# A change to a kernel

A Trainium2 kernel in raw Bass. Each change is traced through the code before it is run; then its result is given, and at the end why.

## The inputs

From the reference program:

~~~python
kernel_name = 'mk_flamingo_gated_d2_seqx_r4_c130c2'
~~~

The reference program's inputs, by name, type and shape:

~~~text
x: float32 [2, 512, 256]
ctx_1024: float32 [2, 1024, 256]
fside_1x1xSxS2_0: float32 [1, 1, 512, 1024]
mask_BxSxS2_bf1: bool [2, 512, 1024]
g_xattn: float32 [2]
g_ffn: float32 [2]
L0_xattn_wq: float32 [256, 256]
L0_xattn_bq: float32 [256]
L0_xattn_wk: float32 [256, 256]
L0_xattn_bk: float32 [256]
L0_xattn_wv: float32 [256, 256]
L0_xattn_bv: float32 [256]
L0_xattn_wo: float32 [256, 256]
L0_xattn_bo: float32 [256]
L0_ffn_ternary_weight: int32 [256, 256]
L0_ffn_bias: float32 [256]
L0_ffn_act_scale: float32 []
L1_xattn_Wq: float32 [1024, 256]
L1_xattn_Wk: float32 [1024, 256]
L1_xattn_Wv: float32 [1024, 256]
L1_xattn_Wp: float32 [256, 1024]
L1_ffn_gate_w: float32 [1024, 256]
L1_ffn_up_w: float32 [1024, 256]
L1_ffn_down_w: float32 [256, 1024]
L1_ffn_s_in: float32 [1]
L1_ffn_s_in_down: float32 [1]
~~~

## The kernel

This version passes the check below. Parts that the changes do not touch are left out, as marked.

~~~python
from contextlib import ExitStack
import concourse.bass as bass
from concourse import mybir
ALU = mybir.AluOpType
ACT = mybir.ActivationFunctionType
AX = mybir.AxisListType
F32 = mybir.dt.float32
F32R = mybir.dt.float32r
BF16 = mybir.dt.bfloat16
FP8 = mybir.dt.float8e4
U8 = mybir.dt.uint8
U32 = mybir.dt.uint32
I32 = mybir.dt.int32
RMAX = bass.bass_isa.ReduceOp.max
P = 128
B, SQ, SK, D = 2, 512, 1024, 256
DC = D // P
NQT = B * SQ // P
NKT = B * SK // P
QT = SQ // P
KC = SK // P
UT = 4
FF = 1024
BLK = 16
EPS = 1e-5
MASKED = -(2.0 ** 100)
ROUND = 1.5 * 2.0 ** 23
GRID = 1.5 * 2.0 ** 22
QB = 127.0
FP4_MAX, FP8_MAX = 6.0, 448.0
ACC_E4 = 128.0
MIN_E4 = 2.0 ** -9
class Layer:
    def __init__(self, name, groups, heads, qscale, bias, passes):
        self.name, self.groups, self.heads = name, groups, heads
# ... lines 36 to 41 left out
        self.phases = B * groups
# ... lines 43 to 51 left out
        self.by_dve = self.units
# ... lines 53 to 69 left out
    def used(self, phase, what=None, last=False):
        n = 0 if what is None else self.order[last].index(what) + 1
        return 5 + phase * (self.by_act + self.by_dve) + n
    def taken(self, phase, what=None, last=False):
        n = 0 if what is None else sum(x[0] != "Y" for x in self.order[last][:self.order[last].index(what) + 1])
        return 5 + phase * self.by_act + n
    def projected(self, phase, what):
        if is_static(phase, 0):
            return PROJECTIONS.index(what) + 1
        return self.taken(phase - 1, what)
def is_static(v, n):
    return isinstance(v, int) and v == n
PROJECTIONS = [("K", 0), ("K", 1), ("Q", 0), ("V", 0), ("V", 1)]
L0 = Layer("l0", 4, 4, 0.25, True, 1)
L1 = Layer("l1", 8, 2, 0.0625, False, 2)
def build(nc, x, ctx, fside, mask, gates, w_l0, wo_l0, b_qk, b_v, b_o, w_tern, b_ffn, act_scale,
          w_l1, wo_l1, gate_w, up_w, down_w, s_in, s_in_down, ident, out):
    ident_in = ident
    with ExitStack() as st:
        def sb(name, shape, dt=F32):
            return st.enter_context(nc.sbuf_tensor(name, shape, dt))
        sems = {}
        def sem(name):
            sems[name] = st.enter_context(nc.semaphore(name))
            return sems[name]
        ident = sb("ident", [P, P])
        ident_bf = sb("ident_bf", [P, P], BF16)
        ones = sb("ones", [P, 64])
        x_sb = sb("x_sb", [P, NQT, D])
        sc = sb("scalars", [P, 16])
        stats = sb("stats", [P, NQT, 6])
# ... lines 101 to 107 left out
        tg = sb("tg", [P, 4])
        big = ExitStack()
        def ab(name, shape, dt=F32):
            return big.enter_context(nc.sbuf_tensor(name, shape, dt))
        probsT = ab("probsT", [P, 2, KC * UT * P])
# ... lines 113 to 116 left out
        with nc.sbuf_tensor("stage", [P, 6144], F32) as stage:
# ... lines 118 to 136 left out
        xn = probsT[:, 0, 0:NQT * D].rearrange("p (t d) -> p t d", d=D)
# ... lines 138 to 143 left out
        def pt_tile(L, t, half):
            j = t % UT
            pt = probsT[:, (t // UT) % 2, :].rearrange("p (c h q) -> p c h q", c=KC, h=L.heads)
            at = (j // L.heads) * P
            return pt[:, half * 4:half * 4 + 4, j % L.heads, at:at + P]
        ff = ExitStack()
        def fb(name, shape, dt=F32):
            return ff.enter_context(nc.sbuf_tensor(name, shape, dt))
        fb("below", [P, 2, KC * UT * P])
        w_raw = fb("w_raw", [P, 3, 2 * FF])
        a_t = fb("a_t", [P, 2 * FF])
        m_t = fb("m_t", [P, 2 * FF])
        s_t = fb("s_t", [P, 2 * FF])
        q_t = fb("q_t", [P, 2 * FF])
        quant = fb("quant", [P, 2 * FF], BF16)
        guT = fb("guT", [P, 2, DC, FF], BF16)
        dnT = fb("dnT", [P, FF // P, D], BF16)
        xqT = fb("xqT", [P, DC, B * SQ], BF16)
        blk = fb("blk", [P, 6, P])
        blk8 = fb("blk8", [P, 2, P], FP8)
        hT = fb("hT", [P, 2, FF // P, P], BF16)
        sig = fb("sig", [P, 2, FF])
        hid = fb("hid", [P, 2, FF])
        wabs = fb("wabs", [P, 3])
        wmax = fb("wmax", [P, 3])
        gsc = fb("gsc", [P, 4, 3])
        ff.close()
        ps = [st.enter_context(nc.psum_tensor(n, s, F32)) for n, s in (
            ("ps_s", [P, 2, SK]), ("ps_t", [P, 2, 512]), ("ps_o", [P, 512]), ("ps_j", [P, 512]))]
        ps_s, ps_t, ps_o, ps_j = ps
        names = ("const x ctx mask small ones identbf tanh var sd xn turn turn_d turn_a mb0 mb1 dve "
                 "fside xint y0 y0_out wraw wabs gmax quant up silu hid down final out "
                 "hT scal poolw").split()
        G = {n: st.enter_context(nc.semaphore("s_" + n)) for n in names}
        S = {L.name: {n: st.enter_context(nc.semaphore(f"{L.name}_{n}")) for n in (
# ... lines 179 to 195 left out
        FRONT_CTX, FRONT_X, FFN0_X, L1_X, FF_W, FF_X = 0, 8, 12, 16, 20, 32
        def turn_taken(k):
            if k < FF_W:
                return (G["turn_d"], k // 2 + 1) if k % 2 == 0 else (G["turn_a"], k // 2 + 1)
            return G["turn_a"], FF_W // 2 + k - FF_W + 1
        @block.sync
        def _(sp):
# ... lines 203 to 205 left out
            def weights(L, dst, src, g, what):
                sp.dma_start(dst[:, :], src[bass.ds(g, 1), :, :].rearrange("a p n -> (a p) n")
                             ).then_inc(S[L.name][what], 16)
# ... lines 209 to 211 left out
            for dst, src in ((tg[:, :], gates.partition_broadcast(P)),
# ... lines 213 to 217 left out
                             (sc[:, 2:3], s_in_down.partition_broadcast(P)),
                             (tern, w_tern.rearrange("(c p) o -> p c o", p=P))):
                sp.dma_start(dst, src).then_inc(G["small"], 16)
            def stack(L, b, nxt):
                s, w = S[L.name], L.width
                if not is_static(nxt, 0):
                    sp.wait_ge(s["scores"], L.tiles * (nxt - 1) + 1)
                for part in range(2):
                    cols = slice(part * 512, (part + 1) * 512)
                    sp.wait_ge(s["split"], 3 * nxt + part + 1)
                    for h in range(L.heads):
                        for half, row, k in L.k_slots:
                            sp.dma_start(k_stack[row:row + w, b, h * L.passes + k, cols].bitcast(F32),
                                         halves[h * w:h * w + w, half, cols].bitcast(F32)
                                         ).then_inc(s["stack"], 16)
                sp.wait_ge(s["split"], 3 * nxt + 3)
                for h in range(L.heads):
                    for half, row in L.q_slots:
                        sp.dma_start(q_stack[row:row + w, b, h, :].bitcast(F32),
                                     halves[h * w:h * w + w, half, SK:].bitcast(F32)
                                     ).then_inc(s["stack"], 16)
            def attention(L, src, src_out):
                s = S[L.name]
                def pair(g, last):
                    stack(L, 1, 2 * g + 1)
                    if not last:
                        sp.wait_ge(s["use"], L.used(2 * g, ("V", 1)))
                        weights(L, w_in, src, g + 1, "w")
                        stack(L, 0, 2 * g + 2)
                        sp.wait_ge(s["use"], L.used(2 * g + 1, ("Y", L.units - 1)))
                        weights(L, w_out, src_out, g + 1, "wo")
                stack(L, 0, 0)
                if L is L0:
                    sp.wait_ge(G["mb0"], QT)
                    sp.wait_ge(G["mb1"], QT)
                with sp.Fori(0, L.groups - 1) as g:
                    pair(g, False)
                pair(L.groups - 1, True)
            attention(L0, w_l0, wo_l0)
            sp.wait_ge(S["l0"]["max"], L0.tiles * L0.phases)
            sp.dma_start(bias_sb[:, :, :], fside.rearrange("a b (t p) k -> p (a b t) k", p=P)
                         ).then_inc(G["fside"], 16)
            sp.wait_ge(S["l0"]["out_d"], L0.by_dve * L0.phases + 1)
            weights(L1, w_in, w_l1, 0, "w")
            weights(L1, w_out, wo_l1, 0, "wo")
            attention(L1, w_l1, wo_l1)
            sp.wait_ge(S["l1"]["out_d"], L1.by_dve * L1.phases + 1)
            for i, wd in enumerate((gate_w, up_w, down_w)):
                n = wd.shape[0] // P
                sp.dma_start(w_raw[:, i, :].rearrange("p (t n) -> p t n", t=n),
                             wd.rearrange("(t p) n -> p t n", p=P)).then_inc(G["wraw"], 16)
            o = out.rearrange("b (t p) d -> p (b t) d", p=P)
            for i in range(NQT):
                sp.wait_ge(G["final"], i + 1)
                sp.dma_start(o[:, i, :], x_sb[:, i, :]).then_inc(G["out"], 16)
            sp.wait_ge(G["out"], 16 * NQT)
        @block.gpsimd
        def _(pool):
            pool.memset(ones[:, :], 1.0).then_inc(G["ones"], 1)
            pool.wait_ge(G["const"], 16)
            pool.tensor_copy(ident_bf[:, :], ident[:, :]).then_inc(G["identbf"], 1)
            def split(L, nxt, c):
                s = S[L.name]
                cols = slice(c * SQ, (c + 1) * SQ)
                if not is_static(nxt, 0):
                    pool.wait_ge(s["stack"], 16 * L.stack_dmas * nxt)
                pool.wait_ge(s["out_a"], L.projected(nxt, PROJECTIONS[c]))
                pool.tensor_tensor(halves[:, 1, cols], raw[:, c, :], halves[:, 0, cols].bitcast(F32),
                                   ALU.subtract).then_inc(s["split"], 1)
            def spread(L, ph, u, last):
                s = S[L.name]
                pool.wait_ge(s["rec"], ph * L.units + u + 2)
                pool.wait_ge(s["use"], L.used(ph, ("R", u - 1), last) if u else L.used(ph))
                pool.tensor_tensor(
                    diag[:, :].rearrange("p (t n) -> p t n", n=P),
                    ident[:, :].unsqueeze(1).to_broadcast([P, UT, P]),
                    rec[:, u % 2, :].unsqueeze(2).to_broadcast([P, UT, P]), ALU.mult).then_inc(s["diag"], 1)
            def attention(L):
                s = S[L.name]
                pool.sem_inc(s["diag"], 2)
                for c in range(3):
                    split(L, 0, c)
                if L is L0:
                    pool.wait_ge(G["mask"], 16)
                    for t in range(QT, 2 * QT):
                        pool.tensor_scalar(mask_bias[:, t, :], mask_u8[:, t, :], -MASKED, MASKED,
                                           ALU.mult, ALU.add).then_inc(G["mb1"], 1)
                def phase(ph, last):
                    if not last:
                        for c in range(3):
                            split(L, ph + 1, c)
                    for u in range(L.units):
                        spread(L, ph, u, last)
                with pool.Fori(0, L.groups - 1) as g:
                    phase(2 * g, False)
                    phase(2 * g + 1, False)
                phase(2 * L.groups - 2, False)
                phase(2 * L.groups - 1, True)
            attention(L0)
            attention(L1)
            pool.wait_ge(G["wabs"], 3)
            pool.partition_all_reduce(wmax[:, :], wabs[:, :], P, RMAX).then_inc(G["gmax"], 1)
        @block.tensor
        def _(pe):
            def turn(first, n, pieces, dt, wait):
                for i in range(n):
                    k = first + i
                    if k >= 2:
                        pe.wait_ge(*turn_taken(k - 2))
                    wait(i)
                    bank = ps_t[:, k % 2, :]
                    if dt is BF16:
                        bank = bank.bitcast(BF16)
                    for q, piece in enumerate(pieces(i)):
                        mm = pe.transpose(bank[:, q * P:(q + 1) * P], piece,
                                          (ident_bf if dt is BF16 else ident)[:, :])
                    mm.then_inc(G["turn"], 1)
            def rows_first(src, per):
                return lambda i: [src[:, 4 * (i % per) + q, (i // per) * P:(i // per + 1) * P]
                                  for q in range(4)]
# ... lines 338 to 460 left out
            for i in range(NQT):
                if i >= 2:
                    pe.wait_ge(G["y0_out"], i - 1)
                for c in range(DC):
                    mm = pe.matmul(ps_s[:, i % 2, 0:D], x_intT[:, c, i * P:(i + 1) * P], w_ffn0[:, c, :],
                                   start=(c == 0), stop=(c == DC - 1))
                mm.then_inc(G["y0"], 1)
            turn(L1_X, 4, rows_first(xn, 2), F32, lambda i: pe.wait_ge(G["xn"], 2 * NQT + 4 * (i % 2) + 4))
            pe.wait_ge(*turn_taken(FF_W - 2))
            pe.wait_ge(*turn_taken(FF_W - 1))
            attention(L1)
            by_in = quant[:, :].rearrange("p (t n) -> p t n", n=D)
            by_ff = quant[:, :].rearrange("p (t n) -> p t n", n=FF)
            def weight_pieces(i):
                m, j = i // 4, i % 4
                if m < 2:
                    return [by_in[:, 4 * (j % 2) + q, (j // 2) * P:(j // 2 + 1) * P] for q in range(4)]
                return [by_ff[:, q % 2, (2 * j + q // 2) * P:(2 * j + q // 2 + 1) * P] for q in range(4)]
            turn(FF_W, 12, weight_pieces, BF16, lambda i: pe.wait_ge(G["quant"], i // 4 + 1))
            turn(FF_X, 4, rows_first(by_in, 2), BF16, lambda i: pe.wait_ge(G["quant"], 4))
            pe.wait_ge(*turn_taken(FF_X + 3))
            def up(i):
                for j in range(2):
                    if i:
                        pe.wait_ge(G["hid" if j else "silu"], i)
                    for half in range(2):
                        for c in range(DC):
                            mm = pe.matmul(ps_s[:, j, half * 512:(half + 1) * 512],
                                           xqT[:, c, i * P:(i + 1) * P],
                                           guT[:, j, c, half * 512:(half + 1) * 512],
                                           start=(c == 0), stop=(c == DC - 1))
                    mm.then_inc(G["up"], 1)
            def down(i):
                pe.wait_ge(G["quant"], 5 + i)
                if i >= 2:
                    pe.wait_ge(G["hT"], i - 1)
                bank = ps_t[:, i % 2, :].bitcast(BF16)
                for c in range(FF // P):
                    mm = pe.transpose(bank[:, c * P:(c + 1) * P], by_ff[:, i % 2, c * P:(c + 1) * P],
                                      ident_bf[:, :])
                mm.then_inc(G["turn"], 1)
                pe.wait_ge(G["hT"], i + 1)
                if i:
                    pe.wait_ge(G["final"], i)
                for c in range(FF // P):
                    mm = pe.matmul(ps_o[:, 0:D], hT[:, i % 2, c, :], dnT[:, c, :],
                                   start=(c == 0), stop=(c == FF // P - 1))
                mm.then_inc(G["down"], 1)
            up(0)
            for i in range(NQT):
                if i + 1 < NQT:
                    up(i + 1)
                down(i)
        @block.scalar
        def _(act):
            def turn_out(first, n, dst):
                for i in range(n):
                    k = first + i
                    if turn_taken(k)[0] is G["turn_a"]:
                        act.wait_ge(G["turn"], k + 1)
                        o, bank = dst(i, ps_t[:, k % 2, :])
                        act.activation(o, bank, ACT.Copy).then_inc(G["turn_a"], 1)
            def attention(L):
                s = S[L.name]
                def exp(t, n, unit, wait):
                    act.wait_ge(s["max"], n + 1)
                    if wait:
                        act.wait_ge(s["rec"], unit)
                    j = t % UT
                    j = (j % L.heads) * L.qtiles + j // L.heads
                    act.activation(probs[:, t % 4, :], probs[:, t % 4, :], ACT.Exp, scale=-1.0,
                                   bias=negmax[:, t % 4:t % 4 + 1],
                                   accum_out=den[:, (t // UT) % 2, j:j + 1]).then_inc(s["probs"], 1)
# ... lines 534 to 559 left out
                def phase(g, b, last):
                    ph = 2 * g + b
                    for t, after in enumerate(L.steps[last]):
                        n = ph * L.tiles + t
                        if t + 2 < L.tiles:
                            exp(t + 2, n + 2, ph * L.units + (t + 2) // UT, (t + 2) % UT == 0)
                        elif not last:
                            exp(t + 2 - L.tiles, n + 2, (ph + 1) * L.units, t + 2 == L.tiles)
                        act.wait_ge(s["turned"], 8 + 2 * n + 2)
                        act.wait_ge(s["pv"], ph * L.units + t // UT + 1)
                        act.activation(pt_tile(L, t, 1), ps_t[:, 1, :].rearrange("p (c q) -> p c q", q=P),
                                       ACT.Copy).then_inc(s["copied_a"], 1)
                        for what in after:
                            if what[0] == "Y":
                                continue
                            act.wait_ge(s["use"], L.used(ph, what, last))
                            if what[0] == "R":
                                act.wait_ge(s["attn"], ph * L.units + what[1] + 1)
                                act.activation(rsum[:, 0:L.qw], ps_j[:, 0:L.qw],
                                               ACT.Copy).then_inc(s["out_a"], 1)
                            else:
                                take(what, g + b, 1 - b, ph + 1)
# ... lines 582 to 586 left out
            def layernorm():
                act.wait_ge(G["var"], ln[0] + 1)
                act.activation(rstd[:, 1, :], rstd[:, 0, :], ACT.Sqrt).then_inc(G["sd"], 1)
                ln[0] += 1
# ... lines 591 to 605 left out
            def weight_out(i, bank):
                m, j = i // 4, i % 4
                bank = bank.bitcast(BF16)[:, 0:512]
                if m < 2:
                    return guT[:, m, j // 2, (j % 2) * 512:(j % 2 + 1) * 512], bank
                return dnT[:, 2 * j:2 * j + 2, :].rearrange("p c n -> p (c n)"), bank
            turn_out(FF_W, 12, weight_out)
            turn_out(FF_X, 4, lambda i, bank: (xqT[:, i // 2, (i % 2) * 512:(i % 2 + 1) * 512],
                                               bank.bitcast(BF16)[:, 0:512]))
            def silu(i):
                act.wait_ge(G["up"], 2 * i + 1)
                if i >= 2:
                    act.wait_ge(G["hid"], i - 1)
                act.activation(sig[:, i % 2, :], ps_s[:, 0, :], ACT.Silu,
                               scale=gsc[:, 3, 0:1]).then_inc(G["silu"], 1)
            silu(0)
            for i in range(NQT):
                if i + 1 < NQT:
                    silu(i + 1)
                act.wait_ge(G["turn"], FF_X + 4 + i + 1)
                if i >= 2:
                    act.wait_ge(G["down"], i - 1)
                act.activation(hT[:, i % 2, :, :].rearrange("p c n -> p (c n)"),
                               ps_t[:, i % 2, :].bitcast(BF16), ACT.Copy).then_inc(G["hT"], 1)
        @block.vector
        def _(dve):
            count = [0]
            def then(ins):
                count[0] += 1
                ins.then_inc(G["dve"], 1)
                dve.wait_ge(G["dve"], count[0])
            def turn_out(first, n, dst):
                for i in range(n):
                    k = first + i
                    if turn_taken(k)[0] is G["turn_d"]:
                        dve.wait_ge(G["turn"], k + 1)
                        o, bank = dst(i, ps_t[:, k % 2, :])
                        dve.tensor_copy(o, bank).then_inc(G["turn_d"], 1)
            lns = [0]
            def layernorm():
                for i in range(NQT):
                    last = dve.bn_stats(stats[:, i, :], x_sb[:, i, :])
                then(last)
                for i in range(NQT):
                    last = dve.bn_aggr(mv[:, i, :], stats[:, i, :])
                then(last)
                dve.tensor_scalar(rstd[:, 0, :], mv[:, :, 1], EPS, None, ALU.add).then_inc(G["var"], 1)
                lns[0] += 1
                dve.wait_ge(G["sd"], lns[0])
                then(dve.reciprocal(rstd[:, 2, :], rstd[:, 1, :]))
                then(dve.tensor_tensor(rstd[:, 3, :], rstd[:, 2, :], rstd[:, 2, :], ALU.mult))
                then(dve.tensor_tensor(rstd[:, 3, :], rstd[:, 3, :], rstd[:, 0, :], ALU.mult))
                then(dve.tensor_scalar(rstd[:, 3, :], rstd[:, 3, :], -0.5, 1.5, ALU.mult, ALU.add))
                then(dve.tensor_tensor(rstd[:, 4, :], rstd[:, 3, :], rstd[:, 2, :], ALU.mult))
                for i in range(NQT):
                    dve.tensor_scalar(xn[:, i, :], x_sb[:, i, :], mv[:, i, 0:1], rstd[:, 4, i:i + 1],
                                      ALU.subtract, ALU.mult).then_inc(G["xn"], 1)
            def attention(L, gate):
                s = S[L.name]
                for name in ("rec", "copied_d", "attn", "out_d"):
                    dve.sem_inc(s[name], 1)
                def maxima(b, t, n):
                    dve.wait_ge(s["scores"], n + 2)
                    dve.wait_ge(s["turned"], 8 + 2 * (n - 3))
                    dve.nop(nofuse=True)
                    qc = t // L.heads
                    bias = mask_bias[:, b * QT + qc, :] if L is L0 else bias_sb[:, qc, :]
                    dve.tensor_tensor_reduce(out=probs[:, t % 4, :], in0=ps_s[:, t % 2, :], in1=bias,
                                             scale=-1.0, scalar=3.0e38, op0=ALU.add, op1=ALU.min,
                                             accum_out=negmax[:, t % 4:t % 4 + 1]).then_inc(s["max"], 1)
                def sums(ph, u, n):
                    dve.wait_ge(s["probs"], n + 1)
                    dve.wait_ge(s["diag"], ph * L.units + u + 1)
                    dve.reciprocal(rec[:, u % 2, :], den[:, u % 2, :]).then_inc(s["rec"], 1)
# ... lines 680 to 690 left out
                def residual(b, ph, u, last):
                    dve.wait_ge(s["use"], L.used(ph, ("Y", u), last))
                    dve.wait_ge(s["out_d"], L.by_dve * ph + u + 1)
                    for i in range(L.qtiles):
                        xt = x_sb[:, b * QT + u * L.qtiles + i, :]
                        ins = dve.scalar_tensor_tensor(out=xt, in0=ps_j[:, i * D:(i + 1) * D], scalar=gate,
                                                       in1=xt, op0=ALU.mult, op1=ALU.add)
                    ins.then_inc(s["out_d"], 1)
                maxima(0, 0, 0)
                maxima(0, 1, 1)
                def phase(g, b, last):
                    ph = 2 * g + b
                    for t, after in enumerate(L.steps[last]):
                        n = ph * L.tiles + t
                        if t + 2 < L.tiles:
                            maxima(b, t + 2, n + 2)
                        elif not last:
                            maxima(1 - b, t + 2 - L.tiles, n + 2)
                        dve.wait_ge(s["turned"], 8 + 2 * n + 1)
                        dve.wait_ge(s["pv"], ph * L.units + t // UT + 1)
                        dve.tensor_copy(pt_tile(L, t, 0), ps_t[:, 0, :].rearrange("p (c q) -> p c q", q=P)
                                        ).then_inc(s["copied_d"], 1)
                        u = t // UT
                        if t % UT == 1 and u > 0:
                            normalise(g, b, ph, u - 1, last)
                        if t % UT == UT - 1:
                            sums(ph, u, n)
                            if u == L.units - 1:
                                normalise(g, b, ph, u, last)
                        for what in after:
                            if what[0] == "Y":
                                residual(b, ph, what[1], last)
                with dve.Fori(0, L.groups - 1) as g:
                    phase(g, 0, False)
                    phase(g, 1, False)
                phase(L.groups - 1, 0, False)
                phase(L.groups - 1, 1, True)
                dve.wait_ge(s["out_d"], L.by_dve * L.phases + 1)
            dve.wait_ge(G["x"], 16)
            layernorm()
# ... lines 731 to 742 left out
                ins = dve.scalar_tensor_tensor(out=x_sb[:, i, :], in0=bo_sb[:, :], scalar=tg[:, 0:1],
                                               in1=x_sb[:, i, :], op0=ALU.mult, op1=ALU.add)
            then(ins)
            dve.wait_ge(G["mb0"], QT)
            dve.wait_ge(G["mb1"], QT)
            attention(L0, tg[:, 0:1])
            layernorm()
# ... lines 750 to 761 left out
            for i in range(NQT):
# ... lines 763 to 766 left out
                ins.then_inc(G["y0_out"], 1)
                dve.wait_ge(G["y0_out"], i + 1)
                ins = dve.scalar_tensor_tensor(out=x_sb[:, i, :], in0=y_tmp[:, i % 2, :], scalar=tg[:, 2:3],
                                               in1=x_sb[:, i, :], op0=ALU.mult, op1=ALU.add)
            then(ins)
            layernorm()
            turn_out(L1_X, 4, lambda i, bank: (xnT[:, i // 2, (i % 2) * 512:(i % 2 + 1) * 512], bank))
            dve.wait_ge(G["fside"], 16)
            attention(L1, tg[:, 1:2])
            layernorm()
            dve.wait_ge(G["wraw"], 48)
            for m in range(3):
                dve.tensor_reduce(wabs[:, m:m + 1], w_raw[:, m, :], AX.X, ALU.max,
                                  apply_absolute_value=True).then_inc(G["wabs"], 1)
            dve.wait_ge(G["gmax"], 1)
            nudge = 1.0 + 2.0 ** -22
            then(dve.reciprocal(gsc[:, 1, :], wmax[:, :]))
            then(dve.tensor_scalar(gsc[:, 0, :], gsc[:, 1, :], FP8_MAX * FP4_MAX, None, ALU.mult))
            dve.tensor_scalar(gsc[:, 1, :], gsc[:, 0, :], 1.0 / FP4_MAX, None, ALU.mult)
            dve.tensor_scalar(gsc[:, 2, :], gsc[:, 0, :], nudge, None, ALU.mult)
            dve.tensor_scalar(sc[:, 3:5], sc[:, 1:3], 1.0 / FP4_MAX, None, ALU.mult)
            dve.tensor_scalar(sc[:, 5:7], sc[:, 1:3], nudge, None, ALU.mult)
            dve.tensor_scalar(gsc[:, 3, 0:2], gsc[:, 0, 0:2], sc[:, 1:2], None, ALU.mult)
            then(dve.tensor_scalar(gsc[:, 3, 2:3], gsc[:, 0, 2:3], sc[:, 2:3], None, ALU.mult))
            then(dve.reciprocal(gsc[:, 3, :], gsc[:, 3, :]))
            then(dve.tensor_scalar(sc[:, 11:12], gsc[:, 3, 2:3], tg[:, 3:4], None, ALU.mult))
            def fp4(src, n, scale6, scale_up, dst):
                nb = n // BLK
                def blocks(v):
                    return v.rearrange("p (b e) -> p b e", e=BLK)
                def spread(v):
                    return v.unsqueeze(2).to_broadcast([P, nb, BLK])
                r = [blk[:, i, 0:nb] for i in range(6)]
                then(dve.tensor_reduce(r[0], blocks(src), AX.X, ALU.max, apply_absolute_value=True))
                then(dve.tensor_scalar(r[1], r[0], scale6, FP8_MAX, ALU.mult, ALU.min))
                dve.tensor_scalar(blk8[:, 0, 0:nb], r[1], ACC_E4, None, ALU.min, saturate=False)
                then(dve.tensor_scalar(blk8[:, 1, 0:nb], r[1], ACC_E4, 0.5, ALU.max, ALU.mult,
                                       saturate=False))
                then(dve.scalar_tensor_tensor(out=r[2], in0=blk8[:, 1, 0:nb], scalar=2.0,
                                              in1=blk8[:, 0, 0:nb], op0=ALU.mult, op1=ALU.add))
                dve.tensor_scalar(r[3], r[2], -ACC_E4, None, ALU.add)
                then(dve.tensor_scalar(r[4], r[2], -ACC_E4, MIN_E4, ALU.add, ALU.max))
                then(dve.reciprocal(r[5], r[4]))
                then(dve.tensor_scalar(r[5], r[5], scale_up, None, ALU.mult))
                a, m, t, q = (v[:, 0:n] for v in (a_t, m_t, s_t, q_t))
                then(dve.tensor_tensor(blocks(a), blocks(src), spread(r[5]), ALU.mult))
                then(dve.tensor_scalar(m.bitcast(U32), a.bitcast(U32), 0x7F800000, None, ALU.bitwise_and))
                then(dve.tensor_scalar(m, m, 1.0, None, ALU.max))
                then(dve.scalar_tensor_tensor(out=t, in0=m, scalar=GRID, in1=a, op0=ALU.mult, op1=ALU.add))
                then(dve.scalar_tensor_tensor(out=q, in0=m, scalar=-GRID, in1=t, op0=ALU.mult, op1=ALU.add))
                then(dve.tensor_scalar(q, q, FP4_MAX, -FP4_MAX, ALU.min, ALU.max))
                return dve.tensor_tensor(blocks(dst), blocks(q), spread(r[3]), ALU.mult)
            for m in range(3):
                if m:
                    dve.wait_ge(G["turn"], FF_W + 4 * m)
                fp4(w_raw[:, m, :], 2 * FF, gsc[:, 1, m:m + 1], gsc[:, 2, m:m + 1],
                    quant[:, :]).then_inc(G["quant"], 1)
            dve.wait_ge(G["turn"], FF_W + 12)
            fp4(xn.rearrange("p t d -> p (t d)"), 2 * FF, sc[:, 3:4], sc[:, 5:6],
                quant[:, :]).then_inc(G["quant"], 1)
            dve.wait_ge(G["turn"], FF_X + 4)
            def residual(i):
                dve.wait_ge(G["down"], i + 1)
                dve.scalar_tensor_tensor(out=x_sb[:, i, :], in0=ps_o[:, 0:D], scalar=sc[:, 11:12],
                                         in1=x_sb[:, i, :], op0=ALU.mult, op1=ALU.add
                                         ).then_inc(G["final"], 1)
            for i in range(NQT):
                dve.wait_ge(G["up"], 2 * i + 2)
# ... lines 835 to 846 left out
def kernel(**inputs):
# ... lines 848 to 851 left out
    def rows_in(w, groups, heads):
        width = P // heads
        d = w.shape[0] // (groups * heads)
        out = np.zeros((groups, heads, width) + w.shape[1:], w.dtype)
        out[:, :, :d] = w.reshape((groups, heads, d) + w.shape[1:])
        return out.reshape((groups, P) + w.shape[1:])
    def in_weights(ws, L):
        g = [rows_in(w, L.groups, L.heads).transpose(0, 2, 1).reshape(L.groups, DC, P, P) for w in ws]
        return np.ascontiguousarray(np.stack(g, 1).transpose(0, 3, 1, 2, 4)).reshape(L.groups, P, -1)
    arrays = {
        "x": v["x"], "ctx": v["ctx_1024"], "fside": v["fside_1x1xSxS2_0"],
        "mask": v["mask_BxSxS2_bf1"].view(np.uint8),
        "gates": np.concatenate([v["g_xattn"], v["g_ffn"]]),
# ... lines 865 to 873 left out
        "act_scale": v["L0_ffn_act_scale"].reshape(1),
        "w_l1": in_weights([v["L1_xattn_Wq"], v["L1_xattn_Wk"], v["L1_xattn_Wv"]], L1),
        "wo_l1": rows_in(np.ascontiguousarray(v["L1_xattn_Wp"].T), L1.groups, L1.heads),
        "gate_w": v["L1_ffn_gate_w"], "up_w": v["L1_ffn_up_w"], "down_w": v["L1_ffn_down_w"],
        "s_in": v["L1_ffn_s_in"], "s_in_down": v["L1_ffn_s_in_down"],
        "ident": np.eye(P, dtype=np.float32),
    }
    nc = bacc.Bacc("TRN2", target_bir_lowering=False, num_devices=1)
    args = {}
    for name in list(arrays):
        arrays[name + "_dram"] = a = np.ascontiguousarray(arrays.pop(name))
        args[name] = nc.dram_tensor(name + "_dram", a.shape, mybir.dt.from_np(a.dtype), kind="ExternalInput").ap()
    out = nc.dram_tensor("out", v["x"].shape, F32, kind="ExternalOutput").ap()
# ... lines 887 to 890 left out
~~~

## The check

Each version is built for the chip and then run in the instruction-level simulator with its race detector on. The run must end, and the outputs must be finite and agree with the reference within bounds. A version can fail by a data race, a semaphore race, a deadlock, NaN or inf, wrong values, a read of memory that it has not written, or a refusal by the build. The simulator fills memory that was never written with NaN and refuses most reads of bytes that still belong to an earlier tile.

## Change 1, to the kernel above

~~~diff
--- before.py
+++ after.py
@@ -22,6 +22,9 @@
 UT = 4
 FF = 1024
 BLK = 16
+SLICE = 512
+NSL = 3 * D * FF // (P * SLICE)
+SLICE_STEPS = 14
 EPS = 1e-5
 MASKED = -(2.0 ** 100)
 ROUND = 1.5 * 2.0 ** 23
@@ -83,7 +86,7 @@
 L0 = Layer("l0", 4, 4, 0.25, True, 1)
 L1 = Layer("l1", 8, 2, 0.0625, False, 2)
 def build(nc, x, ctx, fside, mask, gates, w_l0, wo_l0, b_qk, b_v, b_o, w_tern, b_ffn, act_scale,
-          w_l1, wo_l1, gate_w, up_w, down_w, s_in, s_in_down, ident, out):
+          w_l1, wo_l1, w_ff, s_in, s_in_down, ident, out):
     ident_in = ident
     with ExitStack() as st:
         def sb(name, shape, dt=F32):
@@ -94,6 +97,18 @@
             return sems[name]
         ident = sb("ident", [P, P])
         ident_bf = sb("ident_bf", [P, P], BF16)
+        w_fp4 = sb("w_fp4", [P, NSL, SLICE], BF16)
+        w_abs_in = w_fp4[:, :, :].rearrange("p s n -> p (s n)").bitcast(F32).rearrange(
+            "p (s n) -> p s n", n=SLICE)
+        w_slice = sb("w_slice", [P, SLICE])
+        wa, wm, wt = (sb(n, [P, SLICE]) for n in ("wa", "wm", "wt"))
+        wblk = sb("wblk", [P, 6, SLICE // BLK])
+        wblk8 = sb("wblk8", [P, 2, SLICE // BLK], FP8)
+        wabs = sb("wabs", [P, NSL])
+        wmax_p = sb("wmax_p", [P, 3])
+        wmax = sb("wmax", [P, 3])
+        gsc = sb("gsc", [P, 4, 3])
+        gslice = sb("gslice", [P, 2, 3, NSL // 3])
         ones = sb("ones", [P, 64])
         x_sb = sb("x_sb", [P, NQT, D])
         sc = sb("scalars", [P, 16])
@@ -150,7 +165,6 @@
         def fb(name, shape, dt=F32):
             return ff.enter_context(nc.sbuf_tensor(name, shape, dt))
         fb("below", [P, 2, KC * UT * P])
-        w_raw = fb("w_raw", [P, 3, 2 * FF])
         a_t = fb("a_t", [P, 2 * FF])
         m_t = fb("m_t", [P, 2 * FF])
         s_t = fb("s_t", [P, 2 * FF])
@@ -164,15 +178,12 @@
         hT = fb("hT", [P, 2, FF // P, P], BF16)
         sig = fb("sig", [P, 2, FF])
         hid = fb("hid", [P, 2, FF])
-        wabs = fb("wabs", [P, 3])
-        wmax = fb("wmax", [P, 3])
-        gsc = fb("gsc", [P, 4, 3])
         ff.close()
         ps = [st.enter_context(nc.psum_tensor(n, s, F32)) for n, s in (
             ("ps_s", [P, 2, SK]), ("ps_t", [P, 2, 512]), ("ps_o", [P, 512]), ("ps_j", [P, 512]))]
         ps_s, ps_t, ps_o, ps_j = ps
         names = ("const x ctx mask small ones identbf tanh var sd xn turn turn_d turn_a mb0 mb1 dve "
-                 "fside xint y0 y0_out wraw wabs gmax quant up silu hid down final out "
+                 "fside xint y0 y0_out wraw wabs wslice wfp4 gmax quant up silu hid down final out "
                  "hT scal poolw").split()
         G = {n: st.enter_context(nc.semaphore("s_" + n)) for n in names}
         S = {L.name: {n: st.enter_context(nc.semaphore(f"{L.name}_{n}")) for n in (
@@ -218,6 +229,16 @@
                              (sc[:, 2:3], s_in_down.partition_broadcast(P)),
                              (tern, w_tern.rearrange("(c p) o -> p c o", p=P))):
                 sp.dma_start(dst, src).then_inc(G["small"], 16)
+            for half in range(2):
+                if half:
+                    sp.wait_ge(G["wabs"], 1)
+                sp.dma_start(w_abs_in, w_ff[:, half * NSL // 2:(half + 1) * NSL // 2, :]
+                             ).then_inc(G["wraw"], 16)
+            def load_slice(i):
+                if not is_static(i, 0):
+                    sp.wait_ge(G["wfp4"], SLICE_STEPS * (i - 1) + 8)
+                sp.dma_start(w_slice[:, :], w_ff[:, bass.ds(i, 1), :].rearrange("p a n -> p (a n)")
+                             ).then_inc(G["wslice"], 16)
             def stack(L, b, nxt):
                 s, w = S[L.name], L.width
                 if not is_static(nxt, 0):
@@ -238,20 +259,32 @@
                                      ).then_inc(s["stack"], 16)
             def attention(L, src, src_out):
                 s = S[L.name]
-                def pair(g, last):
+                def pair(g, last, slices=0):
                     stack(L, 1, 2 * g + 1)
+                    if slices > 0:
+                        load_slice(2 * g + 1)
                     if not last:
                         sp.wait_ge(s["use"], L.used(2 * g, ("V", 1)))
                         weights(L, w_in, src, g + 1, "w")
                         stack(L, 0, 2 * g + 2)
+                        if slices > 1:
+                            load_slice(2 * g + 2)
                         sp.wait_ge(s["use"], L.used(2 * g + 1, ("Y", L.units - 1)))
                         weights(L, w_out, src_out, g + 1, "wo")
                 stack(L, 0, 0)
                 if L is L0:
                     sp.wait_ge(G["mb0"], QT)
                     sp.wait_ge(G["mb1"], QT)
-                with sp.Fori(0, L.groups - 1) as g:
-                    pair(g, False)
+                if L is L0:
+                    with sp.Fori(0, L.groups - 1) as g:
+                        pair(g, False)
+                else:
+                    load_slice(0)
+                    with sp.Fori(0, NSL // 2 - 1) as g:
+                        pair(g, False, 2)
+                    pair(NSL // 2 - 1, False, 1)
+                    for g in range(NSL // 2, L.groups - 1):
+                        pair(g, False)
                 pair(L.groups - 1, True)
             attention(L0, w_l0, wo_l0)
             sp.wait_ge(S["l0"]["max"], L0.tiles * L0.phases)
@@ -261,11 +294,6 @@
             weights(L1, w_in, w_l1, 0, "w")
             weights(L1, w_out, wo_l1, 0, "wo")
             attention(L1, w_l1, wo_l1)
-            sp.wait_ge(S["l1"]["out_d"], L1.by_dve * L1.phases + 1)
-            for i, wd in enumerate((gate_w, up_w, down_w)):
-                n = wd.shape[0] // P
-                sp.dma_start(w_raw[:, i, :].rearrange("p (t n) -> p t n", t=n),
-                             wd.rearrange("(t p) n -> p t n", p=P)).then_inc(G["wraw"], 16)
             o = out.rearrange("b (t p) d -> p (b t) d", p=P)
             for i in range(NQT):
                 sp.wait_ge(G["final"], i + 1)
@@ -314,9 +342,9 @@
                 phase(2 * L.groups - 2, False)
                 phase(2 * L.groups - 1, True)
             attention(L0)
+            pool.wait_ge(G["wabs"], 3)
+            pool.partition_all_reduce(wmax[:, :], wmax_p[:, :], P, RMAX).then_inc(G["gmax"], 1)
             attention(L1)
-            pool.wait_ge(G["wabs"], 3)
-            pool.partition_all_reduce(wmax[:, :], wabs[:, :], P, RMAX).then_inc(G["gmax"], 1)
         @block.tensor
         def _(pe):
             def turn(first, n, pieces, dt, wait):
@@ -469,16 +497,17 @@
             pe.wait_ge(*turn_taken(FF_W - 2))
             pe.wait_ge(*turn_taken(FF_W - 1))
             attention(L1)
+            w_in_rows = w_fp4[:, 0:2 * NSL // 3, :].rearrange("p s (t n) -> p (s t) n", n=D)
+            w_ff_rows = w_fp4[:, 2 * NSL // 3:, :].rearrange("p (t s) n -> p t (s n)", t=2)
             by_in = quant[:, :].rearrange("p (t n) -> p t n", n=D)
             by_ff = quant[:, :].rearrange("p (t n) -> p t n", n=FF)
             def weight_pieces(i):
                 m, j = i // 4, i % 4
                 if m < 2:
-                    return [by_in[:, 4 * (j % 2) + q, (j // 2) * P:(j // 2 + 1) * P] for q in range(4)]
-                return [by_ff[:, q % 2, (2 * j + q // 2) * P:(2 * j + q // 2 + 1) * P] for q in range(4)]
-            turn(FF_W, 12, weight_pieces, BF16, lambda i: pe.wait_ge(G["quant"], i // 4 + 1))
-            turn(FF_X, 4, rows_first(by_in, 2), BF16, lambda i: pe.wait_ge(G["quant"], 4))
-            pe.wait_ge(*turn_taken(FF_X + 3))
+                    return [w_in_rows[:, 8 * m + 4 * (j % 2) + q, (j // 2) * P:(j // 2 + 1) * P] for q in range(4)]
+                return [w_ff_rows[:, q % 2, (2 * j + q // 2) * P:(2 * j + q // 2 + 1) * P] for q in range(4)]
+            pe.wait_ge(S["l1"]["out_d"], L1.by_dve * L1.phases + 1)
+            turn(FF_W, 12, weight_pieces, BF16, lambda i: pe.wait_ge(G["wfp4"], SLICE_STEPS * NSL))
             def up(i):
                 for j in range(2):
                     if i:
@@ -491,7 +520,7 @@
                                            start=(c == 0), stop=(c == DC - 1))
                     mm.then_inc(G["up"], 1)
             def down(i):
-                pe.wait_ge(G["quant"], 5 + i)
+                pe.wait_ge(G["quant"], 3 + i)
                 if i >= 2:
                     pe.wait_ge(G["hT"], i - 1)
                 bank = ps_t[:, i % 2, :].bitcast(BF16)
@@ -506,7 +535,13 @@
                     mm = pe.matmul(ps_o[:, 0:D], hT[:, i % 2, c, :], dnT[:, c, :],
                                    start=(c == 0), stop=(c == FF // P - 1))
                 mm.then_inc(G["down"], 1)
+            def turn_x(half):
+                turn(FF_X + 2 * half, 2, lambda c: [by_in[:, 4 * half + q, c * P:(c + 1) * P] for q in range(4)],
+                     BF16, lambda c: pe.wait_ge(G["quant"], half + 1))
+                pe.wait_ge(*turn_taken(FF_X + 2 * half + 1))
+            turn_x(0)
             up(0)
+            turn_x(1)
             for i in range(NQT):
                 if i + 1 < NQT:
                     up(i + 1)
@@ -610,15 +645,17 @@
                     return guT[:, m, j // 2, (j % 2) * 512:(j % 2 + 1) * 512], bank
                 return dnT[:, 2 * j:2 * j + 2, :].rearrange("p c n -> p (c n)"), bank
             turn_out(FF_W, 12, weight_out)
-            turn_out(FF_X, 4, lambda i, bank: (xqT[:, i // 2, (i % 2) * 512:(i % 2 + 1) * 512],
-                                               bank.bitcast(BF16)[:, 0:512]))
             def silu(i):
                 act.wait_ge(G["up"], 2 * i + 1)
                 if i >= 2:
                     act.wait_ge(G["hid"], i - 1)
                 act.activation(sig[:, i % 2, :], ps_s[:, 0, :], ACT.Silu,
                                scale=gsc[:, 3, 0:1]).then_inc(G["silu"], 1)
-            silu(0)
+            for half in range(2):
+                turn_out(FF_X + 2 * half, 2, lambda c, bank: (xqT[:, c, half * 512:(half + 1) * 512],
+                                                              bank.bitcast(BF16)[:, 0:512]))
+                if half == 0:
+                    silu(0)
             for i in range(NQT):
                 if i + 1 < NQT:
                     silu(i + 1)
@@ -660,6 +697,72 @@
                 for i in range(NQT):
                     dve.tensor_scalar(xn[:, i, :], x_sb[:, i, :], mv[:, i, 0:1], rstd[:, 4, i:i + 1],
                                       ALU.subtract, ALU.mult).then_inc(G["xn"], 1)
+            nudge = 1.0 + 2.0 ** -22
+            def weight_scales():
+                dve.wait_ge(G["gmax"], 1)
+                then(dve.reciprocal(gsc[:, 1, :], wmax[:, :]))
+                then(dve.tensor_scalar(gsc[:, 0, :], gsc[:, 1, :], FP8_MAX * FP4_MAX, None, ALU.mult))
+                dve.tensor_scalar(gsc[:, 1, :], gsc[:, 0, :], 1.0 / FP4_MAX, None, ALU.mult)
+                dve.tensor_scalar(gsc[:, 2, :], gsc[:, 0, :], nudge, None, ALU.mult)
+                dve.tensor_scalar(sc[:, 3:5], sc[:, 1:3], 1.0 / FP4_MAX, None, ALU.mult)
+                dve.tensor_scalar(sc[:, 5:7], sc[:, 1:3], nudge, None, ALU.mult)
+                dve.tensor_scalar(gsc[:, 3, 0:2], gsc[:, 0, 0:2], sc[:, 1:2], None, ALU.mult)
+                then(dve.tensor_scalar(gsc[:, 3, 2:3], gsc[:, 0, 2:3], sc[:, 2:3], None, ALU.mult))
+                then(dve.reciprocal(gsc[:, 3, :], gsc[:, 3, :]))
+                dve.tensor_scalar(sc[:, 11:12], gsc[:, 3, 2:3], tg[:, 3:4], None, ALU.mult)
+                then(dve.tensor_copy(gslice[:, :, :, :],
+                                     gsc[:, 1:3, :].unsqueeze(3).to_broadcast([P, 2, 3, NSL // 3])))
+            scales6 = gslice[:, 0, :, :].rearrange("p m s -> p (m s)")
+            scales_up = gslice[:, 1, :, :].rearrange("p m s -> p (m s)")
+            def quantise(i, step):
+                if step >= SLICE_STEPS:
+                    return
+                if step == 0:
+                    dve.wait_ge(G["wslice"], 16 * (i + 1))
+                else:
+                    dve.wait_ge(G["wfp4"], SLICE_STEPS * i + step)
+                dve.nop(nofuse=True)
+                r = [wblk[:, k, :] for k in range(6)]
+                lo, hi = wblk8[:, 0, :], wblk8[:, 1, :]
+                a, m, t = wa[:, :], wm[:, :], wt[:, :]
+                def blocks(v):
+                    return v.rearrange("p (b e) -> p b e", e=BLK)
+                def spread(v):
+                    return v.unsqueeze(2).to_broadcast([P, SLICE // BLK, BLK])
+                if step == 0:
+                    ins = dve.tensor_reduce(r[0], blocks(w_slice[:, :]), AX.X, ALU.max,
+                                            apply_absolute_value=True)
+                elif step == 1:
+                    ins = dve.tensor_scalar(r[1], r[0], scales6[:, bass.ds(i, 1)], FP8_MAX, ALU.mult, ALU.min)
+                elif step == 2:
+                    dve.tensor_scalar(lo, r[1], ACC_E4, None, ALU.min, saturate=False)
+                    ins = dve.tensor_scalar(hi, r[1], ACC_E4, 0.5, ALU.max, ALU.mult, saturate=False)
+                elif step == 3:
+                    ins = dve.scalar_tensor_tensor(out=r[2], in0=hi, scalar=2.0, in1=lo,
+                                                   op0=ALU.mult, op1=ALU.add)
+                elif step == 4:
+                    dve.tensor_scalar(r[3], r[2], -ACC_E4, None, ALU.add)
+                    ins = dve.tensor_scalar(r[4], r[2], -ACC_E4, MIN_E4, ALU.add, ALU.max)
+                elif step == 5:
+                    ins = dve.reciprocal(r[5], r[4])
+                elif step == 6:
+                    ins = dve.tensor_scalar(r[5], r[5], scales_up[:, bass.ds(i, 1)], None, ALU.mult)
+                elif step == 7:
+                    ins = dve.tensor_tensor(blocks(a), blocks(w_slice[:, :]), spread(r[5]), ALU.mult)
+                elif step == 8:
+                    ins = dve.tensor_scalar(m.bitcast(U32), a.bitcast(U32), 0x7F800000, None, ALU.bitwise_and)
+                elif step == 9:
+                    ins = dve.tensor_scalar(m, m, 1.0, None, ALU.max)
+                elif step == 10:
+                    ins = dve.scalar_tensor_tensor(out=t, in0=m, scalar=GRID, in1=a, op0=ALU.mult, op1=ALU.add)
+                elif step == 11:
+                    ins = dve.scalar_tensor_tensor(out=t, in0=m, scalar=-GRID, in1=t, op0=ALU.mult, op1=ALU.add)
+                elif step == 12:
+                    ins = dve.tensor_scalar(t, t, FP4_MAX, -FP4_MAX, ALU.min, ALU.max)
+                else:
+                    ins = dve.tensor_tensor(blocks(w_fp4[:, bass.ds(i, 1), :].rearrange("p a n -> p (a n)")),
+                                            blocks(t), spread(r[3]), ALU.mult)
+                ins.then_inc(G["wfp4"], 1)
             def attention(L, gate):
                 s = S[L.name]
                 for name in ("rec", "copied_d", "attn", "out_d"):
@@ -698,7 +801,7 @@
                     ins.then_inc(s["out_d"], 1)
                 maxima(0, 0, 0)
                 maxima(0, 1, 1)
-                def phase(g, b, last):
+                def phase(g, b, last, weights=False):
                     ph = 2 * g + b
                     for t, after in enumerate(L.steps[last]):
                         n = ph * L.tiles + t
@@ -706,6 +809,8 @@
                             maxima(b, t + 2, n + 2)
                         elif not last:
                             maxima(1 - b, t + 2 - L.tiles, n + 2)
+                        if weights:
+                            quantise(ph, 2 * t)
                         dve.wait_ge(s["turned"], 8 + 2 * n + 1)
                         dve.wait_ge(s["pv"], ph * L.units + t // UT + 1)
                         dve.tensor_copy(pt_tile(L, t, 0), ps_t[:, 0, :].rearrange("p (c q) -> p c q", q=P)
@@ -720,7 +825,13 @@
                         for what in after:
                             if what[0] == "Y":
                                 residual(b, ph, what[1], last)
-                with dve.Fori(0, L.groups - 1) as g:
+                        if weights:
+                            quantise(ph, 2 * t + 1)
+                looped = L.groups - 1 if L is L0 else NSL // 2
+                with dve.Fori(0, looped) as g:
+                    phase(g, 0, False, L is L1)
+                    phase(g, 1, False, L is L1)
+                for g in range(looped, L.groups - 1):
                     phase(g, 0, False)
                     phase(g, 1, False)
                 phase(L.groups - 1, 0, False)
@@ -743,6 +854,13 @@
                 ins = dve.scalar_tensor_tensor(out=x_sb[:, i, :], in0=bo_sb[:, :], scalar=tg[:, 0:1],
                                                in1=x_sb[:, i, :], op0=ALU.mult, op1=ALU.add)
             then(ins)
+            for half in range(2):
+                dve.wait_ge(G["wraw"], 16 * (half + 1))
+                dve.tensor_reduce(wabs[:, half * NSL // 2:(half + 1) * NSL // 2], w_abs_in, AX.X, ALU.max,
+                                  apply_absolute_value=True).then_inc(G["wabs"], 1)
+            dve.wait_ge(G["wabs"], 2)
+            dve.tensor_reduce(wmax_p[:, :], wabs[:, :].rearrange("p (m s) -> p m s", m=3), AX.X, ALU.max
+                              ).then_inc(G["wabs"], 1)
             dve.wait_ge(G["mb0"], QT)
             dve.wait_ge(G["mb1"], QT)
             attention(L0, tg[:, 0:1])
@@ -771,25 +889,10 @@
             then(ins)
             layernorm()
             turn_out(L1_X, 4, lambda i, bank: (xnT[:, i // 2, (i % 2) * 512:(i % 2 + 1) * 512], bank))
+            weight_scales()
             dve.wait_ge(G["fside"], 16)
             attention(L1, tg[:, 1:2])
             layernorm()
-            dve.wait_ge(G["wraw"], 48)
-            for m in range(3):
-                dve.tensor_reduce(wabs[:, m:m + 1], w_raw[:, m, :], AX.X, ALU.max,
-                                  apply_absolute_value=True).then_inc(G["wabs"], 1)
-            dve.wait_ge(G["gmax"], 1)
-            nudge = 1.0 + 2.0 ** -22
-            then(dve.reciprocal(gsc[:, 1, :], wmax[:, :]))
-            then(dve.tensor_scalar(gsc[:, 0, :], gsc[:, 1, :], FP8_MAX * FP4_MAX, None, ALU.mult))
-            dve.tensor_scalar(gsc[:, 1, :], gsc[:, 0, :], 1.0 / FP4_MAX, None, ALU.mult)
-            dve.tensor_scalar(gsc[:, 2, :], gsc[:, 0, :], nudge, None, ALU.mult)
-            dve.tensor_scalar(sc[:, 3:5], sc[:, 1:3], 1.0 / FP4_MAX, None, ALU.mult)
-            dve.tensor_scalar(sc[:, 5:7], sc[:, 1:3], nudge, None, ALU.mult)
-            dve.tensor_scalar(gsc[:, 3, 0:2], gsc[:, 0, 0:2], sc[:, 1:2], None, ALU.mult)
-            then(dve.tensor_scalar(gsc[:, 3, 2:3], gsc[:, 0, 2:3], sc[:, 2:3], None, ALU.mult))
-            then(dve.reciprocal(gsc[:, 3, :], gsc[:, 3, :]))
-            then(dve.tensor_scalar(sc[:, 11:12], gsc[:, 3, 2:3], tg[:, 3:4], None, ALU.mult))
             def fp4(src, n, scale6, scale_up, dst):
                 nb = n // BLK
                 def blocks(v):
@@ -816,14 +919,11 @@
                 then(dve.scalar_tensor_tensor(out=q, in0=m, scalar=-GRID, in1=t, op0=ALU.mult, op1=ALU.add))
                 then(dve.tensor_scalar(q, q, FP4_MAX, -FP4_MAX, ALU.min, ALU.max))
                 return dve.tensor_tensor(blocks(dst), blocks(q), spread(r[3]), ALU.mult)
-            for m in range(3):
-                if m:
-                    dve.wait_ge(G["turn"], FF_W + 4 * m)
-                fp4(w_raw[:, m, :], 2 * FF, gsc[:, 1, m:m + 1], gsc[:, 2, m:m + 1],
-                    quant[:, :]).then_inc(G["quant"], 1)
-            dve.wait_ge(G["turn"], FF_W + 12)
-            fp4(xn.rearrange("p t d -> p (t d)"), 2 * FF, sc[:, 3:4], sc[:, 5:6],
-                quant[:, :]).then_inc(G["quant"], 1)
+            for half in range(2):
+                rows = slice(4 * half, 4 * half + 4)
+                dve.wait_ge(G["xn"], 2 * NQT + 4 * half + 4 + NQT)
+                fp4(xn[:, rows, :].rearrange("p t d -> p (t d)"), FF, sc[:, 3:4], sc[:, 5:6],
+                    quant[:, half * FF:(half + 1) * FF]).then_inc(G["quant"], 1)
             dve.wait_ge(G["turn"], FF_X + 4)
             def residual(i):
                 dve.wait_ge(G["down"], i + 1)
@@ -858,6 +958,8 @@
     def in_weights(ws, L):
         g = [rows_in(w, L.groups, L.heads).transpose(0, 2, 1).reshape(L.groups, DC, P, P) for w in ws]
         return np.ascontiguousarray(np.stack(g, 1).transpose(0, 3, 1, 2, 4)).reshape(L.groups, P, -1)
+    def rows_by_partition(w):
+        return w.reshape(-1, P, w.shape[1]).transpose(1, 0, 2).reshape(P, -1, SLICE)
     arrays = {
         "x": v["x"], "ctx": v["ctx_1024"], "fside": v["fside_1x1xSxS2_0"],
         "mask": v["mask_BxSxS2_bf1"].view(np.uint8),
@@ -874,7 +976,8 @@
         "act_scale": v["L0_ffn_act_scale"].reshape(1),
         "w_l1": in_weights([v["L1_xattn_Wq"], v["L1_xattn_Wk"], v["L1_xattn_Wv"]], L1),
         "wo_l1": rows_in(np.ascontiguousarray(v["L1_xattn_Wp"].T), L1.groups, L1.heads),
-        "gate_w": v["L1_ffn_gate_w"], "up_w": v["L1_ffn_up_w"], "down_w": v["L1_ffn_down_w"],
+        "w_ff": np.ascontiguousarray(np.concatenate(
+            [rows_by_partition(v["L1_ffn_" + n + "_w"]) for n in ("gate", "up", "down")], 1)),
         "s_in": v["L1_ffn_s_in"], "s_in_down": v["L1_ffn_s_in_down"],
         "ident": np.eye(P, dtype=np.float32),
     }
~~~

### Trace

1. Hunks in order.
 - Constants: SLICE 512, NSL = 3·256·1024/(128·512) = 12, SLICE_STEPS 14. `build` takes `w_ff`.
 - Permanent SBUF: `w_fp4`, its F32 alias `w_abs_in`, `w_slice`, `wa/wm/wt`, `wblk`, `wblk8`, `wabs`, `wmax_p`, `wmax`, `gsc`, `gslice`. `w_raw` leaves the overlay.
 - Semaphores `wslice` and `wfp4` are added.
 - SP: two whole-half loads early, `load_slice` inside L1, the old weight loads removed.
 - Pool: the all-reduce moves between L0 and L1.
 - PE: `turn(FF_W…)` reads `w_fp4`; `turn_x` is split around `up(0)`; `down` waits `quant` 3+i.
 - ACT: `turn_out(FF_X…)` is split around `silu(0)`.
 - DVE: `weight_scales`, `quantise`, phase hooks, early reductions, X quantised in two halves.
 - Host: `rows_by_partition`, `w_ff`.

2. Space. Added bytes per partition: 12288 + 2048 + 6144 + 768 + 64 and about 230 more, roughly 21.5 KB. The overlay loses 24576, so the feed-forward peak does not grow. The attention peak grows by that 21.5 KB, and its total cannot be formed because lines 101-107 and 113-116 are left out.

3. Alias. Is `w_abs_in` the right size? 12·512 bf16 is 6144 elements, 3072 in F32, so [128, 6, 512]. The source `w_ff[:, half * NSL // 2:(half + 1) * NSL // 2, :]` is 0:6, then 6:12, which matches. The first bytes are written by DMA and `G["wraw"]` ≥ 16 precedes the first reduce. The second load waits `G["wabs"], 1`, the first reduce's completion, so both the overwrite and the wraw count of 32 are ordered. The third reduce waits wabs 2 and raises it to 3; Pool waits 3 and reads `wmax_p`. The write and the read agree on the name.

4. Could SP's wait on wabs 1 block the DVE on its way there? The wait stands after the small loads and before `stack(L, 0, 0)`. The printed DVE lines before the reductions use x, layernorm, `bo_sb` and `tg`; `mb0`/`mb1` are awaited only afterwards. Nothing printed there needs a stack DMA. Lines 731-742 are left out.

5. Host layout. `by_in` with n=D shows gate/up as [1024, 256]. `reshape(-1, P, 256)` gives eight row tiles, transposed to [P, 8, 256] and cut into four slices of two tiles. `w_in_rows` over slices 0:8 gives 16 rows of 256, and `8 * m + 4 * (j % 2) + q` tops out at 15. Down is [256, 1024]: [P, 2, 1024], four slices; `w_ff_rows` with t=2 rejoins pairs to 1024. The maxima `"p (m s) -> p m s", m=3` group four slices per matrix, which agrees.

6. Scales. `weight_scales` waits gmax. Pool reaches the all-reduce after L0 and needs only wabs 3, so there is no cycle. `gslice` copies `gsc[:, 1:3, :]` four times per matrix; index 0 is the 1/FP4_MAX scale and index 1 the nudged one, the same arguments the old `fp4` call had. The new `sc[:, 11:12]` has no `then`, but the following copy carries one. The Trainium skill's PSUM page says the VectorE queue is strict FIFO, and no later reader comes before that `then`.

7. Steps per slice. L1 has two heads, two q-tiles per unit and eight tiles by UT and QT (the Layer body is partly left out). `quantise(ph, 2 * t)` and `2 * t + 1` for t=0..7 give 0..15, and 14 and 15 return. Phases: `Fori(0, 6)` covers ph 0..11, exactly the twelve slices; then static g=6, then g=7 twice. All 16 phases run.

8. Same-engine dependencies. The Trainium skill's VectorE page says consecutive DVE ops do not make a read-after-write safe. Does every step wait for its producer? Step k waits `SLICE_STEPS * i + step`, the increment of step k−1. Steps 2 and 4 issue two ops and increment on the second; FIFO covers the first. For i=5, step 7 waits 77, which step 6 raises. Step 0 waits only wslice, but r[0]'s last reader, step 1, was already awaited by step 2. This closes.

9. `w_slice` reuse. Load i waits `SLICE_STEPS * (i - 1) + 8`, which is step 7 of slice i−1, the last reader. For i=1 that is 8, for i=6 it is 78, for i=11 it is 148. `wslice` reaches 16(i+1) only from loads issued one after another. Loads: 0; then g=0..4 gives 1..10; then `pair(5, False, 1)` gives 11. All twelve appear.

10. Can SP and DVE block each other? `load_slice(2g+1)` follows `stack(L, 1, 2g+1)`, which belongs to phase 2g, and needs step 7 there, at t=3. DVE in phase 2g needs slice 2g, whose load precedes it on SP. The delayed `w_in` for g+1 serves projections of phase 2g+2, made in phase 2g+1. `load_slice(2g+2)` needs t=3 of phase 2g+1; the delayed `w_out` serves g+1. At phase 0, `load_slice(0)` needs only `stack(L, 0, 0)`. No cycle appears.

11. Operands with run-time offsets include `scales6[:, bass.ds(i, 1)]` as a pointer scalar on DVE, and `w_fp4[:, bass.ds(i, 1), :]` as bf16 output. Both are SBUF, start on partition 0 and stay within 12. Whether the builder takes a run-time scalar pointer is not settled by the printed lines; `normalise` and `take` receive g, but their bodies are left out.

12. Removed waits. SP's `out_d` wait and the `wraw` 48 wait protected the overlay. PE now waits `S["l1"]["out_d"]` at its final value before `turn(FF_W…)`, and ACT writes `guT` after that turn. DVE's own attention ends on the same wait before it writes `a_t` or `quant`. The final residual follows the last Y product, itself behind softmax copies, diag and normalise. PE also waits wfp4 168 = 14·12, met by the end of phase 11.

13. X halves. Layernorm is the fourth, so xn counts run 25..32; the waits are 16+4+8 = 28 and 32. Half h writes `quant[:, h*1024…]`, rows 4h..4h+3 of `by_in`, which `turn_x(h)` reads after quant h+1. The turns are k=32,33, then 34,35, on both engines in one order, matching `turn_taken`. `up(0)` reads only columns 0:128 of `xqT`, from half 0. ACT's `silu(0)` waits up 1, which PE issues before `turn_x(1)`, so the 34/35 copies are reached. The quant total is 2 before hid, so `3 + i` is right. `down(0)` uses bank 0 after `turn_taken(35)`.

14. PSUM at the FF_W turns: `ps_t` banks were last read by the `copied_d`/`copied_a` copies, which precede the last products and thus out_d. `up(0)` writes `ps_s` after all maxima. `gsc[:, 3, 0:1]` reaches ACT through wfp4, PE and `up`.

15. Weighing: no ordering, value or progress fault was found. The riskiest new access is the DMA into `w_slice`, closed by `sp.wait_ge(G["wfp4"], SLICE_STEPS * (i - 1) + 8)`. What stays open is build-side: the space total in attention and the run-time scalar pointer. The forecast is a pass.

Verdict before the run: it passes the check (chance of passing: 77 in 100).

### Result

The version passed the check.

## Why change 1 passed

A near version failed with a data race:

~~~text
RaceCondition: Single-core race (core 0)
READ(probsT) without proper synchronization with prior op WRITE(probsT) which is DVE instruction #1392, but this READ is only synchronized with DVE instructions through #1391.
Prior Instruction I-7911 : DVE TensorScalarPtr wait:S[s_dve]>=41 out=[dt.float32@probsT_set:[[8192, 128], [1, 256]]] in=[dt.float32@x_sb_set:[[2048, 128], [1, 256]], dt.float32@mv_set:[[16, 128], [1, 1]], dt.float32@rstd_set+32:[[40, 128], [1, 1]]] op0=AluOpType.subtract reverse0=False op1=AluOpType.mult reverse1=False apply_transpose=False is_tensor_scalar_addr=False is_scalar_tensor_tensor=False is_tensor_tensor_scan=False negate_second_output=False  update:S[s_xn]++1
[cut]
~~~

From that version to this one (the hunks that bear on the fault; 5 others are left out):

~~~diff
--- before.py
+++ after.py
@@ -914,6 +920,9 @@
                 then(dve.tensor_scalar(q, q, FP4_MAX, -FP4_MAX, ALU.min, ALU.max))
                 return dve.tensor_tensor(blocks(dst), blocks(q), spread(r[3]), ALU.mult)
-            fp4(xn.rearrange("p t d -> p (t d)"), 2 * FF, sc[:, 3:4], sc[:, 5:6],
-                quant[:, :]).then_inc(G["quant"], 1)
+            for half in range(2):
+                rows = slice(4 * half, 4 * half + 4)
+                dve.wait_ge(G["xn"], 2 * NQT + 4 * half + 4 + NQT)
+                fp4(xn[:, rows, :].rearrange("p t d -> p (t d)"), FF, sc[:, 3:4], sc[:, 5:6],
+                    quant[:, half * FF:(half + 1) * FF]).then_inc(G["quant"], 1)
             dve.wait_ge(G["turn"], FF_X + 4)
             def residual(i):
~~~

The weakest place is the feed-forward input. `xn` is a view of `probsT`. The fourth `layernorm()` writes it as eight DVE instructions, each raising `G["xn"]`, and `fp4` reads it next on the same engine. In the original kernel, the weight `fp4` calls and their many `then` waits stood between. This change moves that work into the attention phases, so little is left between write and read.

The passing version keeps order with `dve.wait_ge(G["xn"], 2 * NQT + 4 * half + 4 + NQT)`: 28 for tiles 0–3 and 32 for tiles 4–7, from a base of 24 after three layernorms.

The near version called `fp4` with no such wait. Its message names as prior write I-7911, a TensorScalarPtr at offset 0 of `probsT` that updates `s_xn`: tile 0. It calls the read synchronised only through #1391, one instruction short of that write, #1392. The reader is cut off; it is likely `fp4`'s first `tensor_reduce`.

The deciding rule: a DVE read of bytes that an earlier DVE instruction wrote needs a wait or an explicit drain that covers that write, here even with the writes of tiles 1–7 in between; the Trainium skill's VectorE page says that consecutive DVE instructions do not make a read-after-write safe. The message agrees.

The trace in hindsight. Step 13 decided it: it counts `xn` as 25..32 and the waits as 28 and 32, which recount correctly. It does not say that these waits order DVE's own read after DVE's own writes. Step 12 lists removed waits, but not the weight `fp4` calls whose `then` waits had protected `xn`. Step 8 has the needed rule and applies it only to `quantise`. Steps 2, 4, 7, 10 and 11 lean partly on left-out lines. The pass settles the doubts of step 15 as far as the build goes: the space fits and the run-time scalar pointer is accepted. A run on the chip: not run.

To carry over. When a change moves work away from between a DVE write and a DVE read of the same bytes, check which semaphore wait now orders that pair, since the removed work's waits may have been the only ones doing so.
